# A change to a kernel

A Trainium2 kernel in Tile for eight cores. Each change is traced through the code before it is run; then its result is given, and at the end why.

## The inputs

From the reference program:

~~~python
kernel_name = 'mk_sandwich_d1_jaxref_r8_ff4196'
~~~

The reference program's inputs, by name, type and shape, before any split over the cores:

~~~text
L0_attn_x: bfloat16 [16, 512, 128]
L0_attn_Wq: bfloat16 [128, 128]
L0_attn_Wk: bfloat16 [128, 128]
L0_attn_Wv: bfloat16 [128, 128]
L0_attn_Wo: bfloat16 [128, 128]
L0_attn_W_down_kv: bfloat16 [128, 32]
L0_attn_W_up_k: bfloat16 [32, 128]
L0_attn_W_up_v: bfloat16 [32, 128]
L0_ffn_wq: bfloat16 [128, 128]
L0_ffn_wk: bfloat16 [128, 128]
L0_ffn_wv: bfloat16 [128, 128]
L0_ffn_wo: bfloat16 [128, 128]
L0_ffn_w_router: bfloat16 [128, 8]
L0_ffn_wg: bfloat16 [8, 128, 384]
L0_ffn_wu: bfloat16 [8, 128, 384]
L0_ffn_wd: bfloat16 [8, 384, 128]
L0_ffn_g1: bfloat16 [128]
L0_ffn_g2: bfloat16 [128]
~~~

## The kernel

This version passes the check below.

~~~python
import numpy as np
from concourse import mybir
F32 = mybir.dt.float32
BF16 = mybir.dt.bfloat16
F16 = mybir.dt.float16
ALU = mybir.AluOpType
ACTF = mybir.ActivationFunctionType
AX = mybir.AxisListType
P = "L0_attn_"
Q = "L0_ffn_"
def input_shard_spec():
    return {"L0_attn_x": (("core_a", "core_b", "hbm"), None, None)}
def _tables():
    k = np.arange(128)[:, None]
    q = np.arange(128)[None, :]
    cfix = np.minimum(1.0, np.exp(-2e-4 * (k - q)))
    p = np.arange(128)
    mask = ((p[:, None] % 32) // 8 == np.arange(4)[None, :]).astype(np.float64)
    ones = (p % 32 == 8).astype(np.float64)[:, None]
    first = np.concatenate([cfix, mask, ones], axis=1).astype(np.float32)
    inv = 1.0 / 10000.0 ** (np.arange(0, 8, 2, dtype=np.float32) / 8)
    ang = np.arange(512, dtype=np.float32)[None, :] * inv[p % 4][:, None]
    rope = np.concatenate([np.cos(ang), np.sin(ang)], axis=1).astype(np.float32)
    sel = np.zeros((128, 4, 128), np.float16)
    pat = np.zeros((128, 4, 128), np.float16)
    for i in range(4):
        for j in range(4):
            for d in range(8):
                sel[32 * i + 8 * j + d, j, 32 * i + d] = 1.0
                pat[32 * i + 8 * j + d, j, 32 * i + 8] = -0.5
    half = np.concatenate([np.eye(128, dtype=np.float16), sel.reshape(128, 512), pat.reshape(128, 512)], axis=1)
    return np.ascontiguousarray(first), np.ascontiguousarray(rope), np.ascontiguousarray(half)
def kernel(tc, ins, outs):
    nc = tc.nc
    V, G, A, T = nc.vector, nc.gpsimd, nc.scalar, nc.tensor
    out = outs[0]
    first_np, rope_np, half_np = _tables()
    d_first = nc.inline_tensor(first_np, name="tab_first")
    d_rope = nc.inline_tensor(rope_np, name="tab_rope")
    d_half = nc.inline_tensor(half_np, name="tab_half")
    from contextlib import ExitStack
    with ExitStack() as es:
        cp = es.enter_context(tc.sbuf_pool(name="const", bufs=1))
        wp = es.enter_context(tc.sbuf_pool(name="work", bufs=2))
        pstack = ExitStack()
        pool_now = [pstack.enter_context(tc.psum_pool(name="psum", bufs=1))]
        def ct(shape, dt, name):
            return cp.tile(shape, dt, name=name, tag=name)
        def wt(shape, dt, tag, bufs=2):
            return wp.tile(shape, dt, name=tag, tag=tag, bufs=bufs)
        PSB = {"sc": 2, "pv": 1, "mm": 2, "dg": 1}
        safe = [False]
        SAFE_TAG = {"sc": "g", "pv": "acc", "dg": "u"}
        def ps(tag, shape, dt=F32):
            if safe[0]:
                tag = SAFE_TAG.get(tag, tag)
            return pool_now[0].tile(shape, dt, name=tag, tag=tag, bufs=PSB[tag])
        nhalf = ct([128, 8], F32, "nhalf")
        G.memset(nhalf[:], -0.5)
        warm = ct([128, 1], F32, "warm")
        G.tensor_tensor(warm[:], nhalf[:, 0:1], nhalf[:, 0:1], ALU.mult)
        G.tensor_tensor(warm[:], warm[:], nhalf[:, 0:1], ALU.pow)
        tq = ct([128, 512], F32, "tq")
        G.iota(tq[:], pattern=[[1, 512]], base=-256, channel_multiplier=0, allow_small_or_imprecise_dtypes=True)
        E_ = ct([128, 1024], F32, "etab")
        Ep, Em = E_[:, 0:512], E_[:, 512:1024]
        A.activation(Ep, tq[:], ACTF.Exp, scale=1e-4)
        A.activation(Em, tq[:], ACTF.Exp, scale=-1e-4)
        xt = ct([128, 8, 128], BF16, "xt")
        xin = ins[P + "x"]
        def load_x(eng, b, h):
            eng.dma_start(
                out=xt[:, 4 * b + 2 * h : 4 * b + 2 * h + 2, :],
                in_=xin[b, 256 * h : 256 * h + 256, :].rearrange("(c p) d -> p c d", p=128),
            )
        tabi = ct([128, 128], F16, "tabi")
        ident = tabi[:]
        tab32 = ct([128, 133], F32, "tab32")
        tab16 = ct([128, 1024], F16, "tab16")
        wk = ct([128, 128], BF16, "wk")
        wv = ct([128, 128], BF16, "wv")
        wdn = ct([128, 32], BF16, "wdn")
        wq = ct([128, 128], BF16, "wq")
        wuk = ct([32, 128], BF16, "wuk")
        wuv = ct([32, 128], BF16, "wuv")
        load_x(nc.sync, 0, 0)
        load_x(nc.scalar, 0, 1)
        nc.sync.dma_start(out=wk[:], in_=ins[P + "Wk"][:, :])
        nc.scalar.dma_start(out=wv[:], in_=ins[P + "Wv"][:, :])
        nc.gpsimd.dma_start(out=tabi[:], in_=d_half[:, 0:128])
        nc.sync.dma_start(out=wdn[:], in_=ins[P + "W_down_kv"][:, :])
        nc.scalar.dma_start(out=wuk[:], in_=ins[P + "W_up_k"][:, :])
        nc.sync.dma_start(out=wq[:], in_=ins[P + "Wq"][:, :])
        nc.scalar.dma_start(out=tab32[:], in_=d_first[:, :])
        nc.sync.dma_start(out=wuv[:], in_=ins[P + "W_up_v"][:, :])
        cfix = tab32[:, 0:128]
        kmask = tab32[:, 128:132]
        onesr = tab32[:, 132:133]
        load_x(nc.sync, 1, 0)
        load_x(nc.sync, 1, 1)
        w2 = {}
        for n in ("wq", "wk", "wv"):
            w2[n] = ct([128, 128], BF16, "w2" + n)
            nc.sync.dma_start(out=w2[n][:], in_=ins[Q + n][:, :])
        wo1 = ct([128, 128], BF16, "wo1")
        wo2 = ct([128, 128], BF16, "wo2")
        for t, n in ((wo1, P + "Wo"), (wo2, Q + "wo")):
            src = ins[n][:, :].rearrange("(i j d) n -> j i d n", i=4, j=4)
            for j in range(4):
                nc.sync.dma_start(out=t[32 * j : 32 * j + 32, :], in_=src[j])
        rope = ct([128, 1024], F32, "rope")
        nc.sync.dma_start(out=rope[:], in_=d_rope[:, :])
        cosT, sinT = rope[:, 0:512], rope[:, 512:1024]
        nc.sync.dma_start(out=tab16[:], in_=d_half[:, 128:1152])
        gg = ct([128, 2], BF16, "gg")
        nc.sync.dma_start(out=gg[:, 0:1], in_=ins[Q + "g1"][:].rearrange("(p o) -> p o", o=1))
        nc.sync.dma_start(out=gg[:, 1:2], in_=ins[Q + "g2"][:].rearrange("(p o) -> p o", o=1))
        wr = ct([128, 8], BF16, "wr")
        nc.sync.dma_start(out=wr[:], in_=ins[Q + "w_router"][:, :])
        wg = ct([128, 8, 384], BF16, "wg")
        wu = ct([128, 8, 384], BF16, "wu")
        wd = ct([128, 8, 3, 128], BF16, "wd")
        nc.sync.dma_start(out=wg[:], in_=ins[Q + "wg"][:, :, :].rearrange("x d h -> d x h"))
        nc.sync.dma_start(out=wu[:], in_=ins[Q + "wu"][:, :, :].rearrange("x d h -> d x h"))
        for hc in range(3):
            nc.sync.dma_start(
                out=wd[:, :, hc, :], in_=ins[Q + "wd"][:, 128 * hc : 128 * hc + 128, :].rearrange("x p d -> p x d")
            )
        wuvp = ct([32, 4, 4, 8], BF16, "wuvp")
        wvp = ct([128, 4, 4, 8], BF16, "wvp")
        rot = {}
        gf = ct([128, 2], F32, "gf")
        acomp = ct([128, 32], F16, "acomp")
        v1s = {}
        for b in range(2):
            v1s[b] = ct([128, 4, 16, 9], F16, "v1%d" % b)
            G.memset(v1s[b][:, :, :, 8:9], 1.0)
        def prep_first():
            wkv = ct([128, 128], F16, "wkv")
            wkvT = ct([128, 128], F16, "wkvT")
            V.tensor_tensor(wkv[:], wk[:], wv[:], ALU.add)
            pt = ps("mm", [128, 512], F16)
            T.transpose(pt[:, 0:128], wkv[:], ident)
            A.copy(wkvT[:], pt[:, 0:128])
            pm = ps("mm", [128, 512], F32)
            T.matmul(pm[:, 0:32], wkvT[:], wdn[:], start=True, stop=True)
            A.copy(acomp[:], pm[:, 0:32])
            G.tensor_copy(out=wuvp[:], in_=wuv[:].rearrange("p (i j d) -> p j i d", i=4, j=4))
        def prep_second():
            G.tensor_copy(out=wvp[:], in_=w2["wv"][:].rearrange("p (i j d) -> p j i d", i=4, j=4))
            for n in ("wq", "wk"):
                rot[n] = ct([128, 16, 8], BF16, "rot" + n)
                src = w2[n][:].rearrange("p (h e) -> p h e", e=8)
                G.tensor_scalar(rot[n][:, :, 0:4], src[:, :, 4:8], -1.0, None, ALU.mult)
                G.tensor_copy(out=rot[n][:, :, 4:8], in_=src[:, :, 0:4])
            G.tensor_copy(out=gf[:], in_=gg[:])
        recall = ct([128, 2, 2, 64], F32, "recall")
        def ln_stats(mv, srcs, tag):
            for c, s in enumerate(srcs):
                st = wt([128, 6], F32, "st", 4)
                V.bn_stats(st[:], s)
                V.bn_aggr(mv[:, c, :], st[:])
        def power(dst, src, n):
            G.tensor_tensor(dst, src, nhalf[:, 0:n], ALU.pow)
        x1 = ct([128, 8, 128], F32, "x1")
        yv = ct([128, 8, 128], F32, "yv")
        hv = ct([128, 8, 128], F32, "hv")
        res = [ct([128, 2, 128], BF16, "res%d" % k) for k in range(4)]
        every = [ct([128, 8, 256], BF16, "every%d" % k) for k in range(4)]
        SC1 = 1.0 / (float(np.sqrt(np.float32(128.0))) + 1e-8)
        SC2 = float(8 ** -0.5)
        def transpose_to(dst, src, n, scale=None, tag="mm", act=False):
            pt = ps(tag, [128, 512], F16)
            for c in range(n):
                T.transpose(pt[:, 128 * c : 128 * c + 128], src[:, c, :], ident)
            if act:
                A.activation(dst, pt[:, 0 : 128 * n], ACTF.Copy, scale=1.0 if scale is None else scale)
            elif scale is None:
                V.tensor_copy(out=dst, in_=pt[:, 0 : 128 * n])
            else:
                V.tensor_scalar(dst, pt[:, 0 : 128 * n], scale, None, ALU.mult)
        ynTs = {}
        L1 = {}
        def pre1(b):
            first = b == 0 and not safe[0]
            Ep, Em = (E_[:, 0:512], E_[:, 512:1024])
            if safe[0]:
                Ep = Em = flat["ones"][:]
            xb = xt[:, 4 * b : 4 * b + 4, :]
            mv = wt([128, 4, 2], F32, "mv")
            ln_stats(mv, [xb[:, c, :] for c in range(4)], "a")
            ve = wt([128, 4], F32, "ve")
            V.tensor_scalar(ve[:], mv[:, :, 1], 1e-5, None, ALU.add)
            r = wt([128, 4], F32, "r")
            power(r[:], ve[:], 4)
            xn = wt([128, 4, 128], F16, "xn")
            for c in range(4):
                eng = V if first else G
                last = eng.tensor_scalar(xn[:, c, :], xb[:, c, :], mv[:, c, 0:1], r[:, c : c + 1], ALU.subtract, ALU.mult)
            L1["xn%d" % b] = last.ins
            if first:
                prep_first()
            yield
            xnT = wt([128, 512], F16, "xnT")
            transpose_to(xnT[:], xn, 4, tag="mm")
            yield
            pl = ps("sc" if first else "mm", [128, 512], F32)
            T.matmul(pl[0:32, :], acomp[:], xnT[:], start=True, stop=True)
            latT = wt([32, 512], F16, "latT")
            if first:
                A.copy(latT[:], pl[0:32, :])
            else:
                V.tensor_copy(out=latT[:], in_=pl[0:32, :])
            yield
            qq = [wt([128, 512], F16, "qs0"), wt([128, 512], F16, "qs1")]
            kms = [wt([128, 4, 512], F16, "km0"), wt([128, 4, 512], F16, "km1")]
            pq = ps("sc" if first else "mm", [128, 512], F32)
            T.matmul(pq[:], wq[:], xnT[:], start=True, stop=True)
            V.tensor_tensor(qq[0][:], pq[:], Em, ALU.mult)
            yield
            pk = ps("mm", [128, 512], F32)
            T.matmul(pk[:], wuk[:], latT[:], start=True, stop=True)
            kc0 = wt([128, 512], F16, "kc0")
            kc1 = wt([128, 512], F16, "kc1")
            if first:
                V.scalar_tensor_tensor(kms[0][:, 0, :], pk[:], kmask[:, 0:1], Ep, ALU.mult, ALU.mult)
                V.tensor_tensor(qq[1][:], pq[:], Ep, ALU.mult)
                V.scalar_tensor_tensor(kms[1][:, 0, :], pk[:], kmask[:, 0:1], Em, ALU.mult, ALU.mult)
                V.tensor_tensor(kc0[:], pk[:], Ep, ALU.mult)
                V.tensor_tensor(kc1[:], pk[:], Em, ALU.mult)
            else:
                V.tensor_tensor(kc0[:], pk[:], Ep, ALU.mult)
                G.tensor_scalar(kms[0][:, 0, :], kc0[:], kmask[:, 0:1], None, ALU.mult)
                V.tensor_tensor(kc1[:], pk[:], Em, ALU.mult)
                G.tensor_scalar(kms[1][:, 0, :], kc1[:], kmask[:, 0:1], None, ALU.mult)
                V.tensor_tensor(qq[1][:], pq[:], Ep, ALU.mult)
            yield
            pv_ = ps("mm", [128, 512], F32)
            for c in range(4):
                T.matmul(pv_[:, 128 * c : 128 * c + 128], latT[:, 128 * c : 128 * c + 128], wuvp[:].rearrange("p a b c -> p (a b c)"), start=True, stop=True)
            v1 = v1s[b]
            V.tensor_copy(out=v1[:].rearrange("p c s e -> p (c s) e")[:, :, 0:8], in_=pv_[:].rearrange("p (a e) -> p a e", e=8))
            for j in range(1, 4):
                for s, kc in ((0, kc0), (1, kc1)):
                    G.tensor_scalar(kms[s][:, j, :], kc[:], kmask[:, j : j + 1], None, ALU.mult)
            o1 = wt([128, 4, 128], F16, "o")
            L1[b] = dict(kk=kms, qq=qq, v1=v1, o1=o1)
        OFF = [[(0, 128, 384), (2, 384, 128)], [(1, 256, 256), (2, 0, 256)], [(1, 0, 128), (3, 0, 384)]]
        def attn1(b, j):
            hold = {}
            def begin():
                hold["pv"] = ps("pv", [128, 4, 4, 9], F32)
                hold["dgs"] = wt([128, 4, 512], F32, "dgs", 2)
                hold["n"] = 0
            def pvmm(src, qc, c, i):
                T.matmul(
                    hold["pv"][:, qc, i, :], src, L1[b]["v1"][:, c, j * 4 + i, :],
                    start=(hold["n"] == 0), stop=(hold["n"] >= 48), skip_group_check=True,
                )
                hold["n"] += 1
            def diag(i):
                kk, qq = L1[b]["kk"], L1[b]["qq"]
                rows = slice(32 * i, 32 * i + 32)
                dg = ps("dg", [128, 512], F32)
                for c in range(4):
                    cs = slice(128 * c, 128 * c + 128)
                    T.matmul(dg[:, cs], kk[0][rows, j, cs], qq[0][rows, cs], start=True, stop=True)
                V.tensor_tensor(
                    hold["dgs"][:, i, :].rearrange("p (c q) -> p c q", q=128), dg[:].rearrange("p (c q) -> p c q", q=128),
                    cfix.unsqueeze(1).to_broadcast([128, 4, 128]), ALU.mult,
                )
            def off_block(bk, ip):
                mine = {}
                def qk():
                    kk, qq = L1[b]["kk"], L1[b]["qq"]
                    if bk == 0 and ip == 0:
                        hold["dgs"] = wt([128, 4, 512], F32, "dgs", 2)
                        hold["n"] = 0
                    sc = ps("sc", [128, 2, 512], F32)
                    for u in range(2):
                        rows = slice(32 * (2 * ip + u), 32 * (2 * ip + u) + 32)
                        o = 0
                        for c, qs, w in OFF[bk]:
                            s = 0 if qs > 128 * c else 1
                            T.matmul(sc[:, u, o : o + w], kk[s][rows, j, 128 * c : 128 * c + 128], qq[s][rows, qs : qs + w], start=True, stop=True)
                            o += w
                    mine["pr"] = wt([128, 2, 512], BF16, "pr", 4)
                    A.activation(mine["pr"][:], sc[:], ACTF.Exp, scale=SC1)
                def pvs():
                    if bk == 0 and ip == 0:
                        hold["pv"] = ps("pv", [128, 4, 4, 9], F32)
                    for u in range(2):
                        o = 0
                        for c, qs, w in OFF[bk]:
                            for k in range(w // 128):
                                pvmm(mine["pr"][:, u, o : o + 128], qs // 128 + k, c, 2 * ip + u)
                                o += 128
                def extra():
                    if bk < 2:
                        diag(2 * bk + ip)
                return qk, pvs, extra
            def diag_block():
                mine = {}
                def qk():
                    mine["pr"] = wt([128, 4, 512], BF16, "prd", 2)
                    A.activation(mine["pr"][:], hold["dgs"][:], ACTF.Exp, scale=SC1)
                def pvs():
                    for i in range(4):
                        for c in range(4):
                            pvmm(mine["pr"][:, i, 128 * c : 128 * c + 128], c, c, i)
                    pv = hold["pv"]
                    rc = recall[:, 0, b, 16 * j : 16 * j + 16].rearrange("p (q s) -> p q s", q=4)
                    V.reciprocal(rc, pv[:, :, :, 8])
                    V.tensor_tensor(
                        L1[b]["o1"][:].rearrange("p c (j s e) -> p c j s e", j=4, e=8)[:, :, j],
                        pv[:, :, :, 0:8], rc.unsqueeze(3).to_broadcast([128, 4, 4, 8]), ALU.mult,
                    )
                return qk, pvs, None
            return [off_block(bk, ip) for bk in range(3) for ip in range(2)] + [diag_block()]
        def post1(b):
            xb = xt[:, 4 * b : 4 * b + 4, :]
            o1 = L1[b]["o1"]
            oT = wt([128, 512], F16, "oT")
            transpose_to(oT[:], o1, 4)
            yield
            pa = ps("mm", [128, 512], F32)
            for c in range(4):
                T.matmul(pa[:, 128 * c : 128 * c + 128], oT[:, 128 * c : 128 * c + 128], wo1[:], start=True, stop=True)
            mv = wt([128, 4, 2], F32, "mv")
            ln_stats(mv, [pa[:, 128 * c : 128 * c + 128] for c in range(4)], "b")
            ve = wt([128, 4], F32, "ve")
            V.tensor_scalar(ve[:], mv[:, :, 1], 1e-5, None, ALU.add)
            r = wt([128, 4], F32, "r")
            power(r[:], ve[:], 4)
            t1 = wt([128, 4, 128], F32, "t1")
            for c in range(4):
                V.tensor_scalar(t1[:, c, :], pa[:, 128 * c : 128 * c + 128], mv[:, c, 0:1], r[:, c : c + 1], ALU.subtract, ALU.mult)
            x1b = x1[:, 4 * b : 4 * b + 4, :]
            V.tensor_tensor(x1b, t1[:], xb, ALU.add)
            mv2 = wt([128, 4, 2], F32, "mv2")
            ln_stats(mv2, [x1b[:, c, :] for c in range(4)], "c")
            ve2 = wt([128, 2, 4], F32, "ve2")
            V.tensor_scalar(ve2[:, 1, :], mv2[:, :, 1], 1.0 + 1e-6, 1e-11, ALU.mult, ALU.add)
            G.tensor_scalar(ve2[:, 0, :], mv2[:, :, 1], 1e-5, None, ALU.add)
            r2 = wt([128, 2, 4], F32, "r2")
            power(r2[:, 1, :], ve2[:, 1, :], 4)
            power(r2[:, 0, :], ve2[:, 0, :], 4)
            yn = wt([128, 4, 128], F16, "yn")
            for c in range(4):
                V.tensor_scalar(yn[:, c, :], x1b[:, c, :], mv2[:, c, 0:1], r2[:, 1, c : c + 1], ALU.subtract, ALU.mult)
                G.tensor_scalar(yv[:, 4 * b + c, :], x1b[:, c, :], mv2[:, c, 0:1], r2[:, 0, c : c + 1], ALU.subtract, ALU.mult)
            for _ in range(9 if b == 0 else 7):
                yield
            ynT = wt([128, 512], F16, "ynT")
            transpose_to(ynT[:], yn, 4, gf[:, 0:1])
            ynTs[b] = ynT
            yield
        hnTs = {}
        L2 = {}
        def pre2(b):
            ynT = ynTs[b]
            rp = {}
            for n in ("wk", "wq"):
                pa = ps("mm", [128, 512], F32)
                T.matmul(pa[:], w2[n][:], ynT[:], start=True, stop=True)
                ta = wt([128, 512], F32, "ta")
                V.tensor_tensor(ta[:], pa[:], cosT, ALU.mult)
                yield
                pb = ps("mm", [128, 512], F32)
                T.matmul(pb[:], rot[n][:].rearrange("p a b -> p (a b)"), ynT[:], start=True, stop=True)
                tb = wt([128, 512], F32, "tb")
                V.tensor_tensor(tb[:], pb[:], sinT, ALU.mult)
                yield
                z = wt([128, 512], F16, "rp" + n)
                V.tensor_tensor(z[:], ta[:], tb[:], ALU.add)
                rp[n] = z
            yield
            kmx = wt([128, 1], F32, "kmx")
            V.tensor_reduce(kmx[:], rp["wk"][:], AX.X, ALU.max, apply_absolute_value=True)
            qab = wt([128, 512], F16, "qab")
            V.scalar_tensor_tensor(qab[:], rp["wq"][:], -1.0, rp["wq"][:], ALU.mult, ALU.max)
            sh = wt([128, 512], F16, "mst")
            V.tensor_tensor(sh[:], rp["wq"][:], rp["wk"][:], ALU.mult)
            V.tensor_scalar(kmx[:], kmx[:], 0.54, None, ALU.mult)
            V.scalar_tensor_tensor(sh[:], qab[:], kmx[:, 0:1], sh[:], ALU.mult, ALU.add)
            yield
            kx = wt([128, 4, 512], F16, "kx")
            qx = wt([128, 4, 512], F16, "qx")
            for j in range(4):
                sel = tab16[:, 128 * j : 128 * j + 128]
                yield
                pe_ = ps("mm", [128, 512], F32)
                T.matmul(pe_[:], sel, rp["wk"][:], start=True, stop=True)
                if b == 0:
                    V.tensor_scalar(kx[:, j, :], pe_[:], onesr, None, ALU.add)
                else:
                    A.activation(kx[:, j, :], pe_[:], ACTF.Identity, bias=onesr)
                yield
                pe_ = ps("mm", [128, 512], F32)
                T.matmul(pe_[:], sel, rp["wq"][:], start=True, stop=safe[0])
                if not safe[0]:
                    T.matmul(pe_[:], tab16[:, 512 + 128 * j : 640 + 128 * j], sh[:], start=False, stop=True)
                V.tensor_copy(out=qx[:, j, :], in_=pe_[:])
            yield
            pv_ = ps("mm", [128, 512], F32)
            for c in range(4):
                T.matmul(pv_[:, 128 * c : 128 * c + 128], ynT[:, 128 * c : 128 * c + 128], wvp[:].rearrange("p a b c -> p (a b c)"), start=True, stop=True)
            v2 = wt([128, 4, 16, 9], F16, "v2")
            G.memset(v2[:, :, :, 8:9], 1.0)
            V.tensor_copy(out=v2[:].rearrange("p c s e -> p (c s) e")[:, :, 0:8], in_=pv_[:].rearrange("p (a e) -> p a e", e=8))
            if b not in hnTs:
                hnTs[b] = wt([128, 512], F16, "hnT")
            L2[b] = dict(kx=kx, qx=qx, v2=v2)
            yield
        def attn2(b, qh):
            hold = {"started": False}
            q0 = 256 * qh
            banks = []
            for c in range(2 * qh + 1):
                banks.append([(c, 0, 0, 256), (c, 1, 256, 256)])
                banks.append([(c, 2, 0, 256), (c, 3, 256, 256)])
            cl = 2 * qh + 1
            banks.append([(cl, j, 128 * j, 128) for j in range(4)])
            def block(bk, ip, begin, end):
                mine = {}
                def qk():
                    kx, qx = L2[b]["kx"], L2[b]["qx"]
                    sc = ps("sc", [128, 2, 512], F32)
                    for u in range(2):
                        rows = slice(32 * (2 * ip + u), 32 * (2 * ip + u) + 32)
                        for c, j, off, w in bk:
                            qs = q0 + 256 - w
                            T.matmul(sc[:, u, off : off + w], kx[rows, j, 128 * c : 128 * c + 128], qx[rows, j, qs : qs + w], start=True, stop=True)
                    pr = mine["pr"] = wt([128, 2, 512], BF16, "pr", 4)
                    A.activation(pr[:], sc[:], ACTF.Exp, scale=SC2)
                    n = len(bk)
                    if bk[0][0] >= 2 * qh:
                        dv = pr[:].rearrange("p u (n w) -> p u n w", n=n)[:, :, :, 0:128]
                        G.affine_select(
                            out=dv, in_=dv, pattern=[[0, 2], [0, n], [1, 128]], compare_op=ALU.is_ge, fill=0.0, base=0, channel_multiplier=-1
                        )
                def pvs():
                    if begin:
                        hold["pv"] = ps("pv", [128, 2, 16, 9], F32)
                    pv, pr, v2 = hold["pv"], mine["pr"], L2[b]["v2"]
                    for u in range(2):
                        i = 2 * ip + u
                        for c, j, off, w in bk:
                            for qi in range(2 - w // 128, 2):
                                o = off + 128 * (qi - (2 - w // 128))
                                T.matmul(
                                    pv[:, qi, j * 4 + i, :], pr[:, u, o : o + 128], v2[:, c, j * 4 + i, :],
                                    start=not hold["started"], stop=(c == 0), skip_group_check=True,
                                )
                                hold["started"] = True
                    if end:
                        rc = recall[:, 1, b, 32 * qh : 32 * qh + 32].rearrange("p (q s) -> p q s", q=2)
                        V.reciprocal(rc, pv[:, :, :, 8])
                        o2 = wt([128, 2, 128], F16, "o2")
                        V.tensor_tensor(
                            o2[:].rearrange("p c (s e) -> p c s e", e=8),
                            pv[:, :, :, 0:8], rc.unsqueeze(3).to_broadcast([128, 2, 16, 8]), ALU.mult,
                        )
                        L2[b]["o2", qh] = o2
                return qk, pvs, None
            order = sorted(range(len(banks)), key=lambda k: -banks[k][0][0])
            seq = [(k, ip) for k in order for ip in range(2)]
            return [block(banks[k], ip, n == 0, n == len(seq) - 1) for n, (k, ip) in enumerate(seq)]
        def post2(b, qh):
            hnT = hnTs[b]
            q0 = 256 * qh
            o2 = L2[b]["o2", qh]
            oT = wt([128, 256], F16, "o2T")
            transpose_to(oT[:], o2, 2)
            yield
            yield
            pa = ps("mm", [128, 512], F32)
            for c in range(2):
                T.matmul(pa[:, 128 * c : 128 * c + 128], oT[:, 128 * c : 128 * c + 128], wo2[:], start=True, stop=True)
            ch = 4 * b + 2 * qh
            hb = hv[:, ch : ch + 2, :]
            V.tensor_tensor(hb, pa[:, 0:256].rearrange("p (c d) -> p c d", d=128), yv[:, ch : ch + 2, :], ALU.add)
            mv = wt([128, 2, 2], F32, "mvh")
            ln_stats(mv, [hb[:, c, :] for c in range(2)], "d")
            ms = wt([128, 2], F32, "ms")
            V.tensor_tensor(ms[:], mv[:, :, 0], mv[:, :, 0], ALU.mult)
            V.scalar_tensor_tensor(ms[:], ms[:], 1e-6, mv[:, :, 1], ALU.add, ALU.add)
            rr = wt([128, 2], F32, "rr")
            power(rr[:], ms[:], 2)
            hn = wt([128, 2, 128], F16, "hn")
            for c in range(2):
                V.tensor_scalar(hn[:, c, :], hb[:, c, :], rr[:, c : c + 1], None, ALU.mult)
            for _ in range(5):
                yield
            transpose_to(hnT[:, q0 : q0 + 256], hn, 2, gf[:, 1:2])
            yield
        flat = {}
        def attn_safe(layer, b):
            o = L1[b]["o1"] if layer == 1 else wt([128, 4, 128], F16, "o")
            for qc in range(4):
                if layer == 1:
                    dc = wt([128, 512], F32, "ta")
                    G.iota(dc[:], pattern=[[1, 512]], base=-128 * qc, channel_multiplier=-1, allow_small_or_imprecise_dtypes=True)
                    V.scalar_tensor_tensor(dc[:], dc[:], -1.0, dc[:], ALU.mult, ALU.max)
                    A.activation(dc[:], dc[:], ACTF.Exp, scale=-1e-4)
                for s in range(16):
                    j, i = s // 4, s % 4
                    sc = ps("sc", [128, 512], F32)
                    z = wt([128, 512], F32, "tb")
                    qs = slice(128 * qc, 128 * qc + 128)
                    if layer == 1:
                        rows = slice(32 * i, 32 * i + 32)
                        T.matmul(sc[:], L1[b]["qq"][0][rows, qs], L1[b]["kk"][0][rows, j, :], start=True, stop=True)
                        V.tensor_scalar(z[:], sc[:], SC1, 1e4, ALU.mult, ALU.min)
                        V.scalar_tensor_tensor(z[:], z[:], -1e4, dc[:], ALU.max, ALU.mult)
                        vx = L1[b]["v1"]
                    else:
                        rows = slice(32 * i, 32 * i + 8)
                        T.matmul(sc[:], L2[b]["qx"][rows, j, qs], L2[b]["kx"][rows, j, :], start=True, stop=True)
                        V.tensor_scalar(z[:], sc[:], SC2, None, ALU.mult)
                        G.affine_select(
                            out=z[:], in_=z[:], pattern=[[-1, 512]], compare_op=ALU.is_ge, fill=-3e38, base=128 * qc, channel_multiplier=1
                        )
                        vx = L2[b]["v2"]
                    mx = wt([128, 1], F32, "mx")
                    V.tensor_reduce(mx[:], z[:], AX.X, ALU.max)
                    V.tensor_scalar(z[:], z[:], mx[:, 0:1], None, ALU.subtract)
                    pb = wt([128, 4, 128], F16, "sg", 4)
                    A.activation(pb[:].rearrange("p c k -> p (c k)"), z[:], ACTF.Exp)
                    pT = wt([128, 512], F16, "hh", 4)
                    transpose_to(pT[:], pb, 4)
                    pv = ps("pv", [128, 9], F32)
                    for c in range(4):
                        T.matmul(pv[:], pT[:, 128 * c : 128 * c + 128], vx[:, c, s, :], start=(c == 0), stop=(c == 3))
                    rs = wt([128, 1], F32, "rs")
                    V.reciprocal(rs[:], pv[:, 8:9])
                    V.tensor_scalar(o[:, qc, 8 * s : 8 * s + 8], pv[:, 0:8], rs[:, 0:1], None, ALU.mult)
            if layer == 2:
                for qh in range(2):
                    L2[b]["o2", qh] = o[:, 2 * qh : 2 * qh + 2, :]
        def check_sums():
            ok = wt([128, 256], F32, "ok", 1)
            rv = recall[:].rearrange("p a b c -> p (a b c)")
            V.tensor_scalar(ok[:], rv, 1e-34, None, ALU.is_ge)
            V.scalar_tensor_tensor(ok[:], rv, 1e30, ok[:], ALU.is_le, ALU.mult)
            cnt = wt([128, 1], F32, "cnt", 1)
            V.tensor_reduce(cnt[:], ok[:], AX.X, ALU.add)
            c16 = wt([128, 1], F16, "c16", 1)
            V.tensor_copy(out=c16[:], in_=cnt[:])
            o16 = wt([128, 1], F16, "o16", 1)
            G.memset(o16[:], 1.0)
            pc = ps("mm", [128, 512], F32)
            T.matmul(pc[0:1, 0:1], c16[:], o16[:], start=True, stop=True)
            flag = wt([1, 1], mybir.dt.int32, "flag", 1)
            V.tensor_scalar(flag[:], pc[0:1, 0:1], 32767.5, None, ALU.is_lt)
            flat["flag"] = flag
        def redo():
            safe[0] = True
            flat["ones"] = wt([128, 512], F32, "ones_", 1)
            G.memset(flat["ones"][:], 1.0)
            for b in range(2):
                run(pre1(b))
                attn_safe(1, b)
                run(post1(b))
                run(pre2(b))
                attn_safe(2, b)
                for qh in range(2):
                    run(post2(b, qh))
                run(router(b))
            for x in range(8):
                del xsa[0, 0, x]
            run(moe(0))
            safe[0] = False
        cbs = {}
        def router(b):
            hnT = hnTs[b]
            pl = ps("mm", [128, 512], F32)
            for c in range(4):
                T.matmul(pl[:, 8 * c : 8 * c + 8], hnT[:, 128 * c : 128 * c + 128], wr[:], start=True, stop=True)
            lg = wt([128, 4, 8], F32, "lg")
            V.tensor_copy(out=lg[:], in_=pl[:, 0:32].rearrange("p (c x) -> p c x", x=8))
            m1 = wt([128, 4], F32, "m1")
            V.tensor_reduce(m1[:], lg[:], AX.X, ALU.max)
            m1b = m1[:].unsqueeze(2).to_broadcast([128, 4, 8])
            ld = wt([128, 4, 8], F32, "ld")
            V.tensor_tensor(ld[:], lg[:], m1b, ALU.subtract)
            eq = wt([128, 4, 8], F32, "eq")
            V.tensor_scalar(eq[:], ld[:], 0.0, -1e30, ALU.is_ge, ALU.mult)
            V.tensor_tensor(eq[:], eq[:], ld[:], ALU.add)
            m2 = wt([128, 4], F32, "m2")
            V.tensor_reduce(m2[:], eq[:], AX.X, ALU.max)
            sl = wt([128, 4, 8], F32, "sl")
            V.tensor_tensor(sl[:], ld[:], m2[:].unsqueeze(2).to_broadcast([128, 4, 8]), ALU.is_ge)
            ex = wt([128, 4, 8], F32, "ex")
            A.activation(ex[:], ld[:], ACTF.Exp)
            V.tensor_tensor(ex[:], ex[:], sl[:], ALU.mult)
            sm = wt([128, 4], F32, "sm")
            V.tensor_reduce(sm[:], ex[:], AX.X, ALU.add)
            V.reciprocal(sm[:], sm[:])
            cb = cbs[b] if b in cbs else wt([128, 4, 8], F16, "cb")
            V.tensor_tensor(cb[:], ex[:], sm[:].unsqueeze(2).to_broadcast([128, 4, 8]), ALU.mult)
            cbs[b] = cb
            for _ in range(5):
                yield
        xsa = {}
        def spread(b, x, tag):
            cb = cbs[b]
            pc = ps(tag, [128, 512], F32)
            for c in range(4):
                T.matmul(pc[:, 128 * c : 128 * c + 128], cb[:, c, x : x + 1].to_broadcast([128, 128]), ident, start=True, stop=True)
            if x % 4 == 0:
                xsa["big"] = wt([128, 4, 512], F16, "km%d" % (x // 4))
            xs = xsa["big"][:, x % 4, :]
            V.tensor_tensor(xs, hnTs[b][:], pc[:], ALU.mult)
            xsa[b, 0, x] = xs
        def spreads(b):
            for x in range(8):
                spread(b, x, "mm")
                yield
        def moe(b):
            hnT = hnTs[b]
            accs = [ps("acc", [128, 2, 128], F32), ps("acc", [128, 2, 128], F32)]
            units = [(x, hc) for x in range(8) for hc in range(3)]
            pend = []
            def down(x, hc, hh, half):
                for c in range(2):
                    cc_ = 2 * half + c
                    T.matmul(
                        accs[half][:, c, :], hh[:, 128 * cc_ : 128 * cc_ + 128], wd[:, x, hc, :],
                        start=(x == 0 and hc == 0 and c == 0), stop=(x == 7 and hc == 2), skip_group_check=True,
                    )
            for x, hc in units:
                if (b, 0, x) not in xsa:
                    spread(b, x, "g")
                hs = slice(128 * hc, 128 * hc + 128)
                g = ps("g", [128, 512], F32)
                T.matmul(g[:], wg[:, x, hs], hnT[:], start=True, stop=True)
                u = ps("u", [128, 512], F32)
                T.matmul(u[:], wu[:, x, hs], xsa[b, 0, x], start=True, stop=True)
                sg = wt([128, 512], F16, "sg", 4)
                A.activation(sg[:], g[:], ACTF.Silu)
                hh = wt([128, 512], F16, "hh", 4)
                V.tensor_tensor(hh[:], sg[:], u[:], ALU.mult)
                if len(pend) >= 2:
                    p_ = pend.pop(0)
                    down(*p_, 0)
                    down(*p_, 1)
                pend.append((x, hc, hh))
                if hc == 1 and x < 7 and (b, 0, x + 1) not in xsa:
                    spread(b, x + 1, "g")
                yield
            for half in range(2):
                for p_ in pend:
                    down(*p_, half)
            for k in range(2):
                ch = 4 * b + 2 * k
                f = wt([128, 2, 128], F32, "f")
                mv = wt([128, 2, 2], F32, "mvf")
                ve = wt([128, 2], F32, "vef")
                r = wt([128, 2], F32, "rf")
                V.tensor_tensor(f[:], accs[k][:], hv[:, ch : ch + 2, :], ALU.add)
                ln_stats(mv, [f[:, c, :] for c in range(2)], "e")
                V.tensor_scalar(ve[:], mv[:, :, 1], 1e-5, None, ALU.add)
                power(r[:], ve[:], 2)
                for c in range(2):
                    V.tensor_scalar(f[:, c, :], f[:, c, :], mv[:, c, 0:1], r[:, c : c + 1], ALU.subtract, ALU.mult)
                V.tensor_tensor(res[ch // 2][:], f[:], x1[:, ch : ch + 2, :], ALU.add)
            yield
        def send(cc, k):
            cc.remote_dma_broadcast_einops(every[k][:], res[k][:].rearrange("p c d -> p (c d)"), remote_sem=cc.sems[k], repeat="R p f -> S p R f")
        def store(cc, k, engines):
            cc.wait_inc(cc.sems[k], 16, acquire=[every[k][:]])
            b, h = k // 2, k % 2
            for c in range(2):
                ov = out[:, 256 * h + 128 * c : 256 * h + 128 * c + 128, :].rearrange("(r b) p d -> b p r d", b=2)
                engines[c].dma_start(out=ov[b], in_=every[k][:, :, 128 * c : 128 * c + 128])
        def run(gen, n=None):
            k = 0
            for _ in gen:
                k += 1
                if n is not None and k >= n:
                    return
        held = []
        def weave(blocks, lanes, finish=True):
            lanes = [[list(l), 0.0] for l in lanes]
            for qk, pvs, extra in blocks:
                qk()
                if extra:
                    extra()
                if len(held) >= 2:
                    held.pop(0)()
                held.append(pvs)
                for lane in lanes:
                    if lane[0]:
                        lane[1] += lane[0][0][1]
                    while lane[1] >= 1 and lane[0]:
                        lane[1] -= 1
                        if next(lane[0][0][0], 0) == 0:
                            lane[0].pop(0)
            if finish:
                while held:
                    held.pop(0)()
            for lane in lanes:
                for g_, _ in lane[0]:
                    run(g_)
        def chain(*gens):
            for g_ in gens:
                yield from g_
        def lag(n):
            for _ in range(n):
                yield
        def second():
            prep_second()
            yield
        ET = mybir.EngineType
        run(pre1(0))
        with tc.manual_schedule(engines={ET.PE, ET.Activation}):
            blk = []
            for b in range(2):
                for j in range(4):
                    blk += attn1(b, j)
            weave(blk[0:28], [[(chain(second(), pre1(1)), 0.34)]], False)
            weave(blk[28:], [[(lag(2), 1), (post1(0), 1), (pre2(0), 1.3)]], False)
            weave(attn2(0, 0) + attn2(0, 1), [[(lag(2), 1), (post1(1), 1), (pre2(1), 1.7)], [(lag(9), 1), (post2(0, 0), 1)]], False)
            weave(
                attn2(1, 0) + attn2(1, 1),
                [[(lag(2), 1), (post2(0, 1), 1), (router(0), 1), (spreads(0), 2)], [(lag(9), 1), (post2(1, 0), 1)]],
            )
            pstack.close()
            PSB.update({"g": 2, "u": 3, "acc": 2, "mm": 1})
            pool_now[0] = es.enter_context(tc.psum_pool(name="psum2", bufs=1))
            m0 = moe(0)
            check_sums()
            fill = chain(post2(1, 1), router(1))
            for _ in range(24):
                next(m0)
                next(fill, None)
            run(fill)
            run(m0)
            bad = nc.values_load(flat["flag"][0:1, 0:1], min_val=0, max_val=1)
            with tc.If(bad > 0):
                redo()
            cc = es.enter_context(tc.collective(replica_groups=[list(range(8))], shared_outs=[e[:] for e in every], sems=4))
            send(cc, 0)
            send(cc, 1)
            run(moe(1))
            store(cc, 0, [nc.sync, nc.sync])
            store(cc, 1, [nc.sync, nc.sync])
            send(cc, 2)
            send(cc, 3)
            store(cc, 2, [nc.sync, nc.scalar])
            store(cc, 3, [nc.sync, nc.scalar])
~~~

## The check

Each version is built for the chip and then run in the instruction-level simulator with its race detector on. The run must end, and the outputs must be finite and agree with the reference within bounds. A version can fail by a data race, a semaphore race, a deadlock, NaN or inf, wrong values, a read of memory that it has not written, or a refusal by the build. The simulator fills memory that was never written with NaN and refuses most reads of bytes that still belong to an earlier tile. Tile gives a tile its slot at its first write; tiles of one tag take their slots in the order in which the code first writes them, while other ready work may be reordered; a deadlock over slots is found when the kernel is built.

## Change 1, to the kernel above

~~~diff
--- before.py
+++ after.py
@@ -1,5 +1,5 @@
 import numpy as np
-from concourse import mybir
+from concourse import bass, mybir
 F32 = mybir.dt.float32
 BF16 = mybir.dt.bfloat16
 F16 = mybir.dt.float16
@@ -167,6 +167,11 @@
         hv = ct([128, 8, 128], F32, "hv")
         res = [ct([128, 2, 128], BF16, "res%d" % k) for k in range(4)]
         every = [ct([128, 8, 256], BF16, "every%d" % k) for k in range(4)]
+        x_all = ct([128, 8, 1024], BF16, "x_all")
+        flags = ct([128, 16], F16, "flags")
+        flags_all = ct([128, 8, 16], F16, "flags_all")
+        bad = ct([1, 1], mybir.dt.int32, "bad")
+        o16 = ct([128, 1], F16, "o16")
         SC1 = 1.0 / (float(np.sqrt(np.float32(128.0))) + 1e-8)
         SC2 = float(8 ** -0.5)
         def transpose_to(dst, src, n, scale=None, tag="mm", act=False):
@@ -543,33 +548,37 @@
             rv = recall[:].rearrange("p a b c -> p (a b c)")
             V.tensor_scalar(ok[:], rv, 1e-34, None, ALU.is_ge)
             V.scalar_tensor_tensor(ok[:], rv, 1e30, ok[:], ALU.is_le, ALU.mult)
-            cnt = wt([128, 1], F32, "cnt", 1)
-            V.tensor_reduce(cnt[:], ok[:], AX.X, ALU.add)
-            c16 = wt([128, 1], F16, "c16", 1)
-            V.tensor_copy(out=c16[:], in_=cnt[:])
-            o16 = wt([128, 1], F16, "o16", 1)
-            G.memset(o16[:], 1.0)
+            low = wt([128, 1], F32, "low", 1)
+            V.tensor_reduce(low[:], ok[:], AX.X, ALU.min)
+            V.tensor_copy(out=flags[:], in_=low[:].to_broadcast([128, 16]))
+        def join_flags():
             pc = ps("mm", [128, 512], F32)
-            T.matmul(pc[0:1, 0:1], c16[:], o16[:], start=True, stop=True)
-            flag = wt([1, 1], mybir.dt.int32, "flag", 1)
-            V.tensor_scalar(flag[:], pc[0:1, 0:1], 32767.5, None, ALU.is_lt)
-            flat["flag"] = flag
+            T.matmul(pc[0:1, 0:128], o16[:], flags_all[:].rearrange("p r f -> p (r f)"), start=True, stop=True)
+            tot = wt([1, 1], F32, "tot", 1)
+            V.tensor_reduce(tot[:], pc[0:1, 0:128], AX.X, ALU.add)
+            V.tensor_scalar(bad[:], tot[:], 16383.5, None, ALU.is_lt)
         def redo():
             safe[0] = True
             flat["ones"] = wt([128, 512], F32, "ones_", 1)
             G.memset(flat["ones"][:], 1.0)
-            for b in range(2):
-                run(pre1(b))
-                attn_safe(1, b)
-                run(post1(b))
-                run(pre2(b))
-                attn_safe(2, b)
-                for qh in range(2):
-                    run(post2(b, qh))
-                run(router(b))
-            for x in range(8):
-                del xsa[0, 0, x]
-            run(moe(0))
+            xsa.clear()
+            with tc.For_i(0, 8, 1) as r:
+                V.tensor_copy(out=xt[:].rearrange("p c d -> p (c d)"), in_=x_all[:].rearrange("p r f -> p (r f)")[:, bass.ds(r * 1024, 1024)])
+                for b in range(2):
+                    run(pre1(b))
+                    attn_safe(1, b)
+                    run(post1(b))
+                    run(pre2(b))
+                    attn_safe(2, b)
+                    for qh in range(2):
+                        run(post2(b, qh))
+                    run(router(b))
+                    run(moe(b))
+                    for h in range(2):
+                        nc.sync.dma_start(
+                            out=out[bass.ds(r * 2 + b, 1), 256 * h : 256 * h + 256, :].rearrange("o (c p) d -> p (o c) d", p=128),
+                            in_=res[2 * b + h][:],
+                        )
             safe[0] = False
         cbs = {}
         def router(b):
@@ -730,19 +739,24 @@
             PSB.update({"g": 2, "u": 3, "acc": 2, "mm": 1})
             pool_now[0] = es.enter_context(tc.psum_pool(name="psum2", bufs=1))
             m0 = moe(0)
+            G.memset(o16[:], 1.0)
             check_sums()
+            cc = es.enter_context(
+                tc.collective(replica_groups=[list(range(8))], shared_outs=[e[:] for e in every] + [x_all[:], flags_all[:]], sems=6)
+            )
+            cc.remote_dma_broadcast_einops(x_all[:], xt[:].rearrange("p c d -> p (c d)"), remote_sem=cc.sems[4], repeat="R p f -> S p R f")
+            cc.remote_dma_broadcast_einops(flags_all[:], flags[:], remote_sem=cc.sems[5], repeat="R p f -> S p R f")
             fill = chain(post2(1, 1), router(1))
             for _ in range(24):
                 next(m0)
                 next(fill, None)
             run(fill)
             run(m0)
-            bad = nc.values_load(flat["flag"][0:1, 0:1], min_val=0, max_val=1)
-            with tc.If(bad > 0):
-                redo()
-            cc = es.enter_context(tc.collective(replica_groups=[list(range(8))], shared_outs=[e[:] for e in every], sems=4))
             send(cc, 0)
             send(cc, 1)
+            cc.wait_inc(cc.sems[4], 16, acquire=[x_all[:]])
+            cc.wait_inc(cc.sems[5], 16, acquire=[flags_all[:]])
+            join_flags()
             run(moe(1))
             store(cc, 0, [nc.sync, nc.sync])
             store(cc, 1, [nc.sync, nc.sync])
@@ -750,3 +764,6 @@
             send(cc, 3)
             store(cc, 2, [nc.sync, nc.scalar])
             store(cc, 3, [nc.sync, nc.scalar])
+            val = nc.values_load(bad[0:1, 0:1], min_val=0, max_val=1)
+            with tc.If(val > 0):
+                redo()
~~~

### Trace

1. Hunks in the diff's order.
   - Import: adds `bass`.
   - Const pool: `x_all` [128,8,1024] BF16, `flags` [128,16] F16, `flags_all` [128,8,16] F16, `bad` [1,1] int32, `o16` [128,1] F16.
   - `check_sums`: `cnt`, `c16`, `o16` and `flag` leave the work pool; `low` enters it; the sum becomes a min, copied into `flags`.
   - `join_flags`: new; one `mm` PSUM bank, `tot` in the work pool, result in `bad`.
   - `redo`: a `tc.For_i(0, 8, 1)` with dynamic slices of `x_all` and `out`, `moe(b)` for both b, stores straight from `res`.
   - Main line: `o16` memset, collective opened earlier with 6 semaphores, two extra broadcasts and waits, `values_load` and `If` moved to the end.

2. Flag arithmetic. `ok` holds 0 or 1, `low` is its minimum over 256 columns, and `flags` repeats it 16 times. The gathered row is 8 x 16 = 128 columns. `o16` of ones makes each of the 128 outputs 128, exact in fp32, and their sum is 16384. The test `16383.5, None, ALU.is_lt` gives 0 when all are good. One bad partition removes 16, giving 16368 and so 1. This agrees with the constant.

3. Do the new names have writers? `o16` is written by `G.memset(o16[:], 1.0)` ahead of `check_sums()`, and only `join_flags` reads it. `flags` is written in full by `V.tensor_copy`. `flags_all` and `x_all` are filled by the broadcasts and read only after `cc.wait_inc(cc.sems[4], 16, ...)` and `cc.wait_inc(cc.sems[5], 16, ...)`. `bad` is written by `join_flags` before `values_load`. Each read has an earlier writer under that name.

4. Operand rules. The join matmul has stationary F16 [128,1] and moving F16 [128,128], and writes 512 bytes of a bank on partition 0. `tensor_reduce` takes one PSUM input on Vector and writes SBUF. No GpSimd instruction receives PSUM. The banks in `psum2` stay g 2 + u 3 + acc 2 + mm 1 = 8.

5. Broadcast shapes. `xt` flattened is [128,1024], and "R p f -> S p R f" yields [128,8,1024], the shape of `x_all`. `flags` [128,16] yields [128,8,16]. Sems 4 and 5 each serve one broadcast, while `send` uses 0 to 3, so no wait can be met by another broadcast's increments. `xt` is written again only inside `redo`.

6. Removed waits. The old `values_load` and `If` before the sends disappear, so for their source data sends 0 and 1 depend only on `res[0]` and `res[1]` from `moe(0)`, which Tile tracks. The `If` now follows the stores, and `redo` rewrites `out` rows `r * 2 + b`, the same ordering as `"(r b) p d -> b p r d"`. Tile's access tracking covers the rewrite of `res`. With good sums the body is skipped.

7. Body of `redo`, trip r=0, b=0: `xsa.clear()` forces `spread(0, 0, "g")`, which allocates `km0`; x=4 allocates `km1`. For b=1 the keys (1,0,x) are absent after the clear, so new spreads are made. Trip 3 copies columns 3072 to 4095, and trip 7 copies 7168 to 8191 of 8192. Nothing runs out of bounds. How the builder treats a `For_i` inside an `If` under an open collective is not printed.

8. Space. `x_all` alone adds 8 x 1024 x 2 = 16384 bytes per partition. Does it fit? Const pool in bytes, 32-byte padded:
   - `nhalf`, `warm` 64; `tq` 2048; `etab` 4096; `xt` 2048; `tabi` 256; `tab32` 544; `tab16` 2048: 11104.
   - `wk wv wdn wq wuk wuv` 1344; w2 768; wo 512; `rope` 4096; `gg`, `wr` 64: running 17888.
   - `wg`, `wu`, `wd` 3 x 6144: 36320. `wuvp wvp rot` 1024, `gf` 32, `acomp` 64, `v1` 2304, `wkv`/`wkvT` 512, `recall` 1024: 41280.
   - `x1 yv hv` 12288, `res` 2048, `every` 4 x 4096 = 16384: 72000.
   - New: 16384 + 32 + 256 + 32 + 32 = 16736, giving 88736.

9. Work pool, bufs times slot:
   - `xn xnT latT` 6144; `qs0 qs1` 4096; `km0 km1` 2 x 2 x 4096 = 16384; `kc0 kc1` 4096; `o` 2048: 32768.
   - `dgs` 2 x 8192 = 16384; `pr` 4 x 2048 = 8192; `prd` 8192: 65536.
   - `oT` 2048, `t1` 4096, `yn` 2048, `ynT` 2048, `ta` 4096, `tb` 4096, rp 4096, `qab` 2048, `mst` 2048: 92160.
   - `kx` 8192, `qx` 8192, `v2` 2304, `hnT` 2048, `o2` 1024, `o2T` 1024, `hn` 1024: 115968.
   - `ok` 1024, `ones_` 2048, five router tiles 1280, `cb` 128, `sg` 4096, `hh` 4096, `f` 2048: 130688.
   - Small: 18 tags x 64 = 1152, `st` 128, `low` and `tot` 64: 132032.

10. Total after the change: 88736 + 132032 = 220768 bytes per partition. The Trainium skill's SBUF page gives 224 KiB active on trn2 and about 208 KiB usable once the 16 KiB DMA-descriptor scratch is taken, which is 212992. The excess is 7776 bytes. The version before comes to 72000 + 132096 = 204096, which fits with 8896 to spare; that agrees with its having been built. Could any slot be shared to recover the excess? Both SBUF pools are entered on `es` and stay open to the end; each tag owns its slots, and `x_all` has its own tag in a bufs=1 pool. The only work tags removed total 128 bytes. The scratch is in use too: `nc.gpsimd.dma_start(out=tabi[:], ...)` is a software-generated DMA. Nothing printed shrinks the carveout.

11. Weighing. Flag values, semaphores, shapes and writers all close. The one fault followed to an end is the 220768-byte demand against about 208 KiB, met at build on every schedule. The remaining doubt is whether this build's scratch reservation is really the full 16 KiB, since the demand stays under the raw 229376. The forecast is that the build refuses the kernel for lack of SBUF space.

Verdict before the run: the build refuses it (chance of passing: 21 in 100).

### Result

The version was refused by the build.

~~~text
ValueError: Not enough space for pool "work" with 128.9375 kb per partition, max_allocated=0 in MemoryType.SB. There was 121.1875 kb per partition left
Pool allocated at kernel.py:55
~~~

## Trying a fix

Steps 8 to 10 found this fault. The message's 128.9375 kb for pool "work" is step 9's 132032 bytes; 121.1875 kb was left after the constants grown by x_all. The gap is 7.75 kb, 7936 bytes. One dgs slot is 8192 bytes, so one buffer fewer covers it; halving prd would give only 4096.

~~~diff
--- before.py
+++ after.py
@@ -256,5 +256,5 @@
             def begin():
                 hold["pv"] = ps("pv", [128, 4, 4, 9], F32)
-                hold["dgs"] = wt([128, 4, 512], F32, "dgs", 2)
+                hold["dgs"] = wt([128, 4, 512], F32, "dgs", 1)
                 hold["n"] = 0
             def pvmm(src, qc, c, i):
@@ -280,5 +280,5 @@
                     kk, qq = L1[b]["kk"], L1[b]["qq"]
                     if bk == 0 and ip == 0:
-                        hold["dgs"] = wt([128, 4, 512], F32, "dgs", 2)
+                        hold["dgs"] = wt([128, 4, 512], F32, "dgs", 1)
                         hold["n"] = 0
                     sc = ps("sc", [128, 2, 512], F32)
~~~

The work pool falls to 120.9375 kb against 121.1875 kb, leaving 256 bytes. The single dgs slot closes no cycle: the Exp in diag_block that reads it precedes, in the fixed Activation order, everything the next j needs, and the next diag(0) is written later in the code. The main risk is a second fault hidden by the first, above all the For_i inside the If, or the dynamic slices of out. Chance of passing: 66 in 100.

The patched version passed the check.

The run confirms that the work pool now fits and that the fixed PE and Activation orders build and pass with one `dgs` slot; the patched version was not run on a chip. The patch cures the fault for the check and keeps all of the change. It gives up the second `dgs` slot: the first `diag` of the next `j` cannot write before the Exp of the previous `diag_block` has read. `begin` is called nowhere, so the run does not test its hunk.

## Why change 1 failed

The rule, that a pool must fit in what the pools before it leave, comes from the message; the Trainium skill's SBUF page gives about 208 KiB usable. Before the change the kernel had under 9 KiB per partition to spare, and that protected it. `x_all` takes 16 KiB in a `bufs=1` pool that stays open to the end, under a tag of its own, so it shares no slot.

On a chip. The build refuses this version, so no program exists and nothing reaches a chip.

The trace in hindsight. Step 10 decided it, with the sums of steps 8 and 9.

Step 10 is false in this number: "The excess is 7776 bytes". The message gives 7936. The 160 bytes between them are not accounted for by any printed const tile; the 8896 bytes to spare in the version before likely shrink by the same amount.

The result settles the doubt in step 11 about the scratch: the limit behaves as about 208 KiB, not 224. The loop inside an `If` under an open collective, left open in step 7, builds in the patched version. With good sums its body is skipped, so the pass says little of what the body computes.

To carry over. When a change adds a tile under a new tag or enlarges the slots of a tag, add up every tag times its slots, over all the SBUF pools open at the same time, against about 208 KiB per partition, and look for a large tag that can do with one slot fewer or whose last user has finished.
